# Chain of four attention layers, the last multi-head with group normalisation

A Trainium2 kernel in raw Bass, and a series of changes to it. Each change is traced through the code, then its result is given.

Two pairs of images pass through three single-head attention layers and then a group-normalised layer of eight heads, which is cut into `UNITS` = 8 units of four heads. The sync engine moves images, weights and results (the scalar engine loads two of the weight groups), the tensor engine runs all products into the PSUM tensors `PS`, the scalar engine takes exponents and copies, the vector engine takes maxima, sums and quotients, and the gpsimd engine prepares group factors and splits the row maxima in two parts. In the last layer a unit goes through `stack`, `score3`, `max_rows`, `score_t` and `mix3`, with the matching copies and reductions on the other engines. Every engine has one program, and only counted semaphores such as `exps3`, `aug_out` and `o_out` order one against another. PSUM regions are reused from stage to stage, so many waits protect a bank and carry no data.

## The inputs

The reference program's inputs, by name, type and shape:

~~~text
x: float32 [4, 64, 16, 16]
L0_conv_Wq: float32 [32, 64]
L0_conv_bq: float32 [32]
L0_conv_Wk: float32 [32, 64]
L0_conv_bk: float32 [32]
L0_conv_Wv: float32 [64, 64]
L0_conv_bv: float32 [64]
L1_conv_Wf: float32 [8, 64]
L1_conv_bf: float32 [8]
L1_conv_Wg: float32 [8, 64]
L1_conv_bg: float32 [8]
L1_conv_Wh: float32 [64, 64]
L1_conv_bh: float32 [64]
L1_conv_gamma: float32 [1]
L2_conv_Wq: float32 [64, 64]
L2_conv_Wk: float32 [64, 64]
L2_conv_Wv: float32 [64, 64]
L2_conv_gamma: float32 [1]
L3_conv_gn_w: float32 [64]
L3_conv_gn_b: float32 [64]
L3_conv_qkv_w: float32 [192, 64]
L3_conv_qkv_b: float32 [192]
L3_conv_proj_w: float32 [64, 64]
L3_conv_proj_b: float32 [64]
L3_conv_gproj_w: float32 [64, 64]
L3_conv_gproj_b: float32 [64]
~~~

## The kernel

This version passes the check below. Parts that the changes do not touch are left out, as marked.

~~~python
from contextlib import ExitStack
import numpy as np
import concourse.bass as bass
from concourse import mybir
B, C, N = 4, 64, 256
PAIRS = 2
P = 128
HALF = N // 2
HID0 = 32
HID1 = 8
HEADS, HD = 8, 8
GROUP = 2
KINDS3 = 3
Q_LOW = (2, 3)
K_LOW = (1, 3)
QUAD = 32
MAXROW = KINDS3 * HD
HPG = P // QUAD
EPS = 1e-5
VALUES0 = 4
GROUPS = [
    [("w0", P), ("cols", 16)],
# ... lines 23 to 27 left out
COLS = ["b0", "b1", "bv0", "gamma1", "gamma2", "bq3", "bk3", "ones_rows",
        "gn_w", "gn_b", "proj_b", "gproj_b", "minus_ones_rows", "bv3"]
def places():
    at, where, spans = 0, {}, []
    for group in GROUPS:
        first = at
        for name, width in group:
            where[name] = (at, width)
            at += width
        spans.append((first, at))
    return where, spans, at
def conv_attention_chain(nc: bass.Bass, x: bass.AP, pack: bass.AP, out: bass.AP):
    f32, f32r = mybir.dt.float32, mybir.dt.float32r
    ALU, ACT, AX = mybir.AluOpType, mybir.ActivationFunctionType, mybir.AxisListType
# ... lines 42 to 44 left out
    R = range(PAIRS)
    UNITS = 4 * PAIRS
    with ExitStack() as ctx:
        def sb(name, shape, dt=f32):
            return ctx.enter_context(nc.sbuf_tensor(name, shape, dt))
        def pair_sb(name, shape, dt=f32):
            return [sb(f"{name}{p}", shape, dt) for p in R]
        def pair_sem(name):
            return [ctx.enter_context(nc.semaphore(f"{name}{p}")) for p in R]
        W = sb("W", [P, width])
        def w(name):
            a, n = where[name]
            return W[:, a:a + n]
        def col(name):
            a = where["cols"][0] + COLS.index(name)
            return W[:, a:a + 1]
# ... lines 61 to 65 left out
        X = pair_sb("X", [P, N])
# ... lines 67 to 69 left out
        V = pair_sb("V", [P, 2, P])
        VS = pair_sb("VS", [P, 2, P])
        NM = [[sb(f"NM{p}{b}", [P, 2]) for b in range(2)] for p in R]
        SUM = pair_sb("SUM", [P, 2, 2])
        RS = pair_sb("RS", [P, 2, 2])
        RB = pair_sb("RB", [P, N])
        ATT = pair_sb("ATT", [P, N])
        E = [[sb(f"E{p}{b}", [P, 2, N]) for b in range(2)] for p in R]
        ET = [[sb(f"ET{p}{b}", [P, 2, N]) for b in range(2)] for p in R]
        ST6 = pair_sb("ST6", [P, 6])
        MV = pair_sb("MV", [P, 2])
        GM = pair_sb("GM", [P, 9])
        half_pow = sb("half_pow", [P, 1])
        XN = pair_sb("XN", [P, N])
        QH, QL = pair_sb("QH", [P, N], f32r), pair_sb("QL", [P, N], f32r)
        KH, KL = pair_sb("KH", [P, N], f32r), pair_sb("KL", [P, N], f32r)
        sel = {k: sb(f"sel_{k}", [P, 2, HEADS, QUAD], f32r) for k in ("qh", "ql", "kh", "kl")}
        QKS = [sb(f"QKS{i}", [P, 2, N], f32r) for i in range(4)]
        QSA = [sb(f"QSA{i}", [P, N], f32r) for i in range(2)]
        NM3 = [sb(f"NM3{i}", [P, 2, HPG]) for i in range(2)]
        AUGW = [sb(f"AUGW{i}", [P, 2, P], f32r) for i in range(2)]
        E3 = [sb(f"E3{i}", [P, HPG, 2, N]) for i in range(3)]
        VA = pair_sb("VA", [P, 2, 2, HEADS, QUAD])
        OS = [sb(f"OS{i}", [P, 2, N]) for i in range(2)]
        R3 = [sb(f"R3{i}", [P, 4, HPG]) for i in range(2)]
        ON = pair_sb("ON", [P, 2, 2, C])
        OT = pair_sb("OT", [P, N])
        Y = pair_sb("Y", [P, N])
        PS = [ctx.enter_context(nc.psum_tensor(f"PS{p}", [P, 2048], f32)) for p in R]
# ... lines 99 to 113 left out
        w_loaded = [ctx.enter_context(nc.semaphore(f"w_loaded{g}")) for g in range(len(GROUPS))]
        prep_vector = ctx.enter_context(nc.semaphore("prep_vector"))
        ones_set = ctx.enter_context(nc.semaphore("ones_set"))
        idle_set = ctx.enter_context(nc.semaphore("idle_set"))
        prep_pool = ctx.enter_context(nc.semaphore("prep_pool"))
        q_made, k_made, v_made = pair_sem("q_made"), pair_sem("k_made"), pair_sem("v_made")
        q_out, k_out, v_out = pair_sem("q_out"), pair_sem("k_out"), pair_sem("v_out")
        a2_made = ctx.enter_context(nc.semaphore("a2_made"))
        a2_out = ctx.enter_context(nc.semaphore("a2_out"))
# ... lines 123 to 137 left out
        stacked, stack_out, scores3, maxima3, max_high, max_parts = (
            ctx.enter_context(nc.semaphore(n)) for n in
            ("stacked", "stack_out", "scores3", "maxima3", "max_high", "max_parts"))
        aug_made, aug_out, scores_t, exps3, mixed3 = (
            ctx.enter_context(nc.semaphore(n)) for n in
            ("aug_made", "aug_out", "scores_t", "exps3", "mixed3"))
        o_out, o_out_v, turned3, recips3, on_out = (
            ctx.enter_context(nc.semaphore(n))
            for n in ("o_out", "o_out_v", "turned3", "recips3", "on_out"))
        second_norm = ctx.enter_context(nc.semaphore("second_norm"))
        out_bias_made = ctx.enter_context(nc.semaphore("out_bias_made"))
        back_made, ot_out, proj_made = (
            ctx.enter_context(nc.semaphore(n)) for n in ("back_made", "ot_out", "proj_made"))
        y_out, stored = pair_sem("y_out"), pair_sem("stored")
        def rows_of_maxima(u):
            return AUGW[u % 2][:, :, :].rearrange("q h (j r) -> q h j r", r=QUAD)
        def t_of(u, two):
            return t_late if two == 1 and u >= 6 else t_banks
        def mix_of(u):
            if u == 6:
                return bank_b[0][:, 0:N]
            if u == 7:
                return bank_a[1][:, 0:N]
            return mix_bank[:, 0:N]
        def score_bank(two):
            return (s_low, s_high)[two]
        block = ctx.enter_context(nc.Block())
        @block.sync
        def _(sp):
            for p in R:
                sp.dma_start(X[p][:, :], x_pairs[p]).then_inc(x_loaded[p], 16)
            for g, (a, z) in enumerate(spans):
                if g not in (0, VALUES0):
                    sp.dma_start(W[:, a:z], pack[:, a:z]).then_inc(w_loaded[g], 16)
            for p in R:
                sp.wait_ge(y_out[p], 1)
                sp.dma_start(out_pairs[p], Y[p][:, :]).then_inc(stored[p], 16)
            for p in R:
                sp.wait_ge(stored[p], 16)
        ZEROED = 2 * PAIRS + len(sel) + 1
        PREPARED = ZEROED + PAIRS + 1 + 2 * KINDS3
        @block.gpsimd
        def _(pool):
# ... lines 181 to 199 left out
            def group_rstd(p):
                pool.wait_ge(stat[p], (5, 6)[p])
                pool.tensor_tensor(GM[p][:, 3:4], GM[p][:, 2:3], half_pow[:, :], ALU.pow)\
                    .then_inc(rstd[p], 1)
            def parts_of_maxima(u):
                rows, maxima_u = rows_of_maxima(u), NM3[u % 2][:, :, :]
                pool.wait_ge(maxima3, 2 * u + 2)
                if u >= 2:
                    pool.wait_ge(aug_made, u - 1)
                pool.tensor_copy(rows[:, :, :, MAXROW], maxima_u).then_inc(max_high, 1)
                pool.wait_ge(max_high, u + 1)
                pool.tensor_tensor(rows[:, :, :, MAXROW + 1], maxima_u,
                                   rows[:, :, :, MAXROW].bitcast(f32), ALU.subtract)\
                    .then_inc(max_parts, 1)
            def second_factors():
                m = GM[1]
                pool.wait_ge(rstd[1], 1)
                pool.tensor_tensor(m[:, 4:5], m[:, 3:4], col("gn_w"), ALU.mult)\
                    .then_inc(second_norm, 1)
                pool.wait_ge(second_norm, 1)
                pool.tensor_scalar(m[:, 5:6], m[:, 8:9], m[:, 4:5], col("gn_b"), ALU.mult,
                                   ALU.subtract).then_inc(second_norm, 1)
            def second_normalised():
                m = GM[1]
                pool.wait_ge(second_norm, 2)
                pool.tensor_scalar(m[:, 6:7], MV[1][:, 0:1], m[:, 4:5], m[:, 5:6], ALU.mult,
                                   ALU.subtract).then_inc(second_norm, 1)
                pool.tensor_scalar(XN[1][:, :], X[1][:, :], m[:, 4:5], m[:, 5:6], ALU.mult,
                                   ALU.subtract).then_inc(xn_out[1], 1)
            group_rstd(0)
            group_rstd(1)
            second_factors()
            parts_of_maxima(0)
            second_normalised()
            for u in range(1, UNITS):
                parts_of_maxima(u)
        @block.tensor
        def _(pe):
            def keep_clock(n, bank):
                for _ in range(n):
                    pe.matmul(bank[:, 0:N], idle[:, 0:P], idle[:, :], start=True, stop=True)
            def halves(t, rows, half):
                return t[rows, half * HALF:(half + 1) * HALF]
            def values(layer, tokens, p):
                if layer == 0:
                    pe.wait_ge(w_loaded[VALUES0], 16)
                bank = v3_bank if layer == 3 else bank_c[p][:, 0:N]
                if layer == 3 and p == 1:
                    pe.wait_ge(stat[1], 8)
                for half in range(2):
                    mm = pe.matmul(bank[:, half * P:(half + 1) * P],
                                   tokens[:, half * HALF:(half + 1) * HALF], w(f"wv{layer}"),
                                   start=True, stop=True)
                mm.then_inc(v_made[p], 1)
            def values1(p):
                if p == 0:
                    pe.wait_ge(ones_set, 1)
                for half in range(2):
                    to = bank_c[p][:, N + half * P:N + (half + 1) * P]
                    pe.matmul(to, one_rows[:, :], w("vb1"), start=True, stop=False)
                    mm = pe.matmul(to, X[p][:, half * HALF:(half + 1) * HALF], w("wv1"),
                                   start=False, stop=True)
                mm.then_inc(v_made[p], 1)
            def spread_reciprocals(layer, p):
                pe.wait_ge(recips[p], layer + 1)
                if layer == 0 and p == 1:
                    pe.wait_ge(rows_out[0], 1)
                elif layer == 2:
                    pe.wait_ge(rows_out[1 - p], 1 + p)
                for half in range(2):
                    at = p * N + half * HALF
                    for b in range(2):
                        mm = pe.matmul(bank_d[1][b * C:(b + 1) * C, at:at + HALF],
                                       RS[p][:, b, half:half + 1].broadcast_to([P, C]),
                                       ident, start=True, stop=True)
                mm.then_inc(rows_made[p], 1)
            def project(layer, p):
                if layer == 0:
                    pe.wait_ge(x_loaded[p], 16)
                    if p == 0:
                        pe.wait_ge(w_loaded[0], 16)
                else:
                    if p == 0:
                        pe.wait_ge(w_loaded[layer], 16)
                    pe.wait_ge(x_new[p], layer)
                if layer == 2 and p == 0:
                    pe.wait_ge(a2_out, 1)
                lhs = A2[:, :] if layer == 2 else w(f"w{layer}")
                pe.matmul(bank_a[p][:, 0:N], lhs, X[p][:, :], start=True, stop=True)\
                    .then_inc(q_made[p], 1)
            def query_key_product():
                pe.wait_ge(w_loaded[2], 16)
                pe.matmul(bank_d[0][:, 0:P], w("nq2"), w("nk2"), start=True, stop=True)\
                    .then_inc(a2_made, 1)
            def out_bias_product():
                pe.wait_ge(w_loaded[3], 16)
                pe.matmul(bank_d[0][:, P:P + 1], w("wp3"), col("bv3"), start=True,
                          stop=True).then_inc(out_bias_made, 1)
            def score(layer, p):
                pe.wait_ge(q_out[p], layer + 1)
                if layer < 2:
                    pe.wait_ge(k_out[p], layer + 1)
                lhs = Qs[p]
                rhs = X[p] if layer == 2 else K0s[p]
                size = C if layer == 2 else QUAD
                for half in range(2):
                    for b in range(2):
                        rows = slice(b * size, (b + 1) * size)
                        bank = (bank_a, bank_b)[b][p]
                        mm = pe.matmul(bank[:, half * N:(half + 1) * N], halves(lhs, rows, half),
                                       rhs[rows, :], start=True, stop=True)
                        if half == 1:
                            mm.then_inc(scores[p], 1)
            def turn(layer, b, p):
                bank = (bank_a, bank_b)[b][p]
                pe.wait_ge(exps[p], 2 * layer + b + 1)
                if layer == 0 and p == 0 and b == 0:
                    pe.wait_ge(w_loaded[1], 16)
                for m in range(2):
                    for n in range(2):
                        tp = pe.transpose(bank[:, m * N + n * HALF:m * N + (n + 1) * HALF],
                                          E[p][b][:, n, m * HALF:(m + 1) * HALF], ident)
                tp.then_inc(turned[p], 1)
            def mix(layer, p):
                pe.wait_ge(v_out[p], layer + 1)
                if layer != 1:
                    pe.wait_ge(turned_out[p], layer // 2 + 1)
                    pe.wait_ge(turned_out1[p], layer // 2 + 1)
                lhs, rhs = (VS[p], E[p]) if layer == 1 else (V[p], ET[p])
                for m in range(2):
                    for b in range(2):
                        mm = pe.matmul(bank_c[p][b * C:(b + 1) * C, 0:N],
                                       lhs[:, m, b * C:(b + 1) * C], rhs[b][:, m, :],
                                       start=(m == 0), stop=(m == 1))
                mm.then_inc(mixed[p], 1)
            def group_means(p):
                pe.wait_ge(stat[p], 2)
                if p == 1:
                    pe.wait_ge(v_out[0], 4)
                pe.matmul(mean_banks[p][:, 0:2], w("gavg"), MV[p][:, :], start=True, stop=True)\
                    .then_inc(group_mean[p], 1)
            def project3(p):
                if p == 0:
                    pe.wait_ge(w_loaded[3], 16)
                    pe.wait_ge(stat[0], 8)
                else:
                    pe.wait_ge(second_norm, 3)
                    pe.wait_ge(stack_out, 4)
                pe.matmul(mean_banks[p][:, 0:1], w("wg3"), GM[p][:, 6:7], start=True, stop=True)\
                    .then_inc(gfeat_made[p], 1)
                pe.wait_ge(xn_out[p], 1)
                pe.matmul(k3_banks[p], w("wk3"), XN[p][:, :], start=True, stop=True)\
                    .then_inc(k_made[p], 1)
                pe.matmul(q3_banks[p], w("wq3"), XN[p][:, :], start=True, stop=True)\
                    .then_inc(q_made[p], 1)
            def stack(u):
                p, b, g = u // 4, u // 2 % 2, u % 2
                if u == 0:
                    pe.wait_ge(prep_pool, PREPARED)
                else:
                    pe.wait_ge(stack_out, u)
                if u == 4:
                    pe.wait_ge(q_low[1], 1)
                for i, side, hi, lo, high, low in ((1, "k", KH, KL, k_high, k_low),
                                                   (0, "q", QH, QL, q_high, q_low)):
                    if u % 4 == 0:
                        pe.wait_ge(high[p], 1)
                        pe.wait_ge(low[p], 1)
                    for part, t in (("h", hi), ("l", lo)):
                        lhs = sel[side + part][:, b, g * HPG:(g + 1) * HPG, :]
                        mm = pe.matmul(stack_bank[:, i * N:(i + 1) * N],
                                       lhs.rearrange("c h r -> c (h r)"), t[p][:, :],
                                       start=(part == "h"), stop=(part == "l"))
                mm.then_inc(stacked, 1)
            def score3(u, two):
                pe.wait_ge(stack_out, u + 1)
                if u > 0:
                    pe.wait_ge(maxima3, 2 * u - 1 + two)
                elif two == 1:
                    pe.wait_ge(x_new[1], 3)
                bank = score_bank(two)
                for half in range(2):
                    for j in (2 * two, 2 * two + 1):
                        rows = slice(j * QUAD, j * QUAD + MAXROW)
                        at = (j % 2) * 2 * N + half * N
                        mm = pe.matmul(bank[:, at:at + N],
                                       QKS[u % 4][rows, 0, half * HALF:(half + 1) * HALF],
                                       QKS[u % 4][rows, 1, :], start=True, stop=True)
                mm.then_inc(scores3, 1)
            def max_rows(u):
                pe.wait_ge(max_parts, u + 1)
                if u == 1:
                    pe.wait_ge(stat[1], 8)
                elif u == 2:
                    pe.wait_ge(v_out[1], 4)
                elif u > 2:
                    pe.wait_ge(o_out, u - 2)
                for half in range(2):
                    mm = pe.matmul(row_bank[:, half * HALF:(half + 1) * HALF],
                                   AUGW[u % 2][:, half, :], ident_r[:, :], start=True, stop=True)
                mm.then_inc(aug_made, 1)
            def score_t(u, two):
                pe.wait_ge(aug_out, u + 1)
                if u == 0 and two == 0:
                    pe.wait_ge(turned_out[1], 2)
                    pe.wait_ge(turned_out1[1], 2)
                elif u == 6 and two == 1:
                    pe.wait_ge(maxima3, 2 * UNITS)
                elif u == 7:
                    pe.wait_ge(exps3, 13 + two)
                else:
                    pe.wait_ge(exps3, 2 * u + two)
                for m in range(2):
                    for j in (2 * two, 2 * two + 1):
                        rows = slice(j * QUAD, (j + 1) * QUAD)
                        at = (j % 2) * 2 * N + m * N
                        mm = pe.matmul(t_of(u, two)[:, at:at + N],
                                       QKS[u % 4][rows, 1, m * HALF:(m + 1) * HALF],
                                       QSA[u % 2][rows, :], start=True, stop=True)
                mm.then_inc(scores_t, 1)
            def mix3(u):
                p, b, g = u // 4, u // 2 % 2, u % 2
                pe.wait_ge(exps3, 2 * u + 2)
                pe.wait_ge(v_out[p], 4)
                if u < 6:
                    pe.wait_ge(aug_out, u + 3)
                if 0 < u < 6:
                    pe.wait_ge(o_out, u)
                if u == 6:
                    pe.wait_ge(maxima3, 2 * UNITS - 1)
                for m in range(2):
                    for j in range(HPG):
                        mm = pe.matmul(mix_of(u)[j * QUAD:(j + 1) * QUAD, :],
                                       VA[p][:, m, b, g * HPG + j, :], E3[u % 3][:, j, m, :],
                                       start=(m == 0), stop=(m == 1))
                mm.then_inc(mixed3, 1)
            def turn3(batch, groups, n):
                if n != 4:
                    pe.wait_ge(o_out, (2, 4, 5, 0, 6)[n - 1])
                if n in (3, 4):
                    pe.wait_ge(o_out_v, n - 2)
                if n in (3, 5):
                    pe.wait_ge(on_out, n - 1)
                if n == 1:
                    pe.wait_ge(stack_out, UNITS)
                if n == 2:
                    pe.wait_ge(maxima3, 2 * UNITS - 1)
                if n == 4:
                    pe.wait_ge(exps3, 15)
                bank = (stack_bank, turn_bank, turn_bank, turn_late)[batch]
                for g in groups:
                    for half in range(2):
                        at = (2 * g + half) * P
                        tp = pe.transpose(bank[:, at:at + P],
                                          OS[batch % 2][:, g, half * HALF:(half + 1) * HALF], ident)
                tp.then_inc(turned3, 1)
            def back3(p):
                pe.wait_ge(on_out, (2, 5)[p])
                bank = (stack_bank, back_late)[p]
                if p == 1:
                    pe.wait_ge(exps3, 2 * UNITS)
                for half in range(2):
                    tp = pe.transpose(bank[:, half * HALF:(half + 1) * HALF],
                                      ON[p][:, half, :, :].rearrange("q b c -> q (b c)"), ident)
                tp.then_inc(back_made, 1)
            def out3(p):
                pe.wait_ge(ot_out, p + 1)
                bank = (stack_bank, back_late)[p]
                pe.matmul(bank[:, 0:N], w("wp3"), OT[p][:, :], start=True, stop=True)\
                    .then_inc(proj_made, 1)
            pe.wait_ge(idle_set, 1)
            keep_clock(9, bank_d[0])
            project(0, 0)
            project(0, 1)
            score(0, 0)
            keep_clock(2, bank_d[0])
            score(0, 1)
            values(0, X[0], 0)
            values(0, X[1], 1)
            keep_clock(4, bank_d[0])
            turn(0, 0, 0)
            turn(0, 1, 0)
            spread_reciprocals(0, 0)
            mix(0, 0)
            query_key_product()
            turn(0, 0, 1)
            project(1, 0)
            turn(0, 1, 1)
            spread_reciprocals(0, 1)
# ... lines 489 to 511 left out
            spread_reciprocals(2, 1)
            keep_clock(6, bank_b[0])
            project3(0)
            mix(2, 1)
            stack(0)
            values(3, XN[0], 0)
            score3(0, 0)
            score3(0, 1)
            stack(1)
            group_means(1)
            keep_clock(4, bank_b[1])
            score3(1, 0)
            stack(2)
            keep_clock(6, bank_b[1])
            score3(1, 1)
            max_rows(0)
            stack(3)
            keep_clock(2, bank_b[1])
            score_t(0, 0)
            score3(2, 0)
            project3(1)
            score3(2, 1)
            score_t(0, 1)
            max_rows(1)
            values(3, XN[1], 1)
            score_t(1, 0)
            score3(3, 0)
            score3(3, 1)
            max_rows(2)
            stack(4)
            score_t(1, 1)
            mix3(0)
            score_t(2, 0)
            score3(4, 0)
            score3(4, 1)
            max_rows(3)
            stack(5)
            score_t(2, 1)
            mix3(1)
            score_t(3, 0)
            score3(5, 0)
            score3(5, 1)
            max_rows(4)
            stack(6)
            score_t(3, 1)
            mix3(2)
            score_t(4, 0)
            score3(6, 0)
            score3(6, 1)
            max_rows(5)
            stack(7)
            score_t(4, 1)
            mix3(3)
            score_t(5, 0)
            score3(7, 0)
            score3(7, 1)
            max_rows(6)
            turn3(0, (0, 1), 1)
            score_t(5, 1)
            mix3(4)
            score_t(6, 0)
            score_t(6, 1)
            max_rows(7)
            turn3(1, (0, 1), 2)
            score_t(7, 0)
            mix3(5)
            score_t(7, 1)
            mix3(6)
            turn3(2, (0, 1), 3)
            turn3(3, (0,), 4)
            mix3(7)
            back3(0)
            pe.wait_ge(exps3, 2 * UNITS)
            turn3(3, (1,), 5)
            out3(0)
            keep_clock(2, spare_late)
            back3(1)
            keep_clock(3, spare_late)
            out3(1)
        @block.scalar
        def _(act):
            def queries(layer, p):
                if layer == 0 and p == 0:
                    act.wait_ge(w_loaded[0], 16)
                act.wait_ge(q_made[p], layer + 1)
                if layer < 2:
                    rows = slice(0, 2 * HID0)
                    act.activation(Qs[p][rows, :], bank_a[p][rows, 0:N], ACT.Identity,
                                   bias=col(f"b{layer}")[rows, :]).then_inc(q_out[p], 1)
                else:
                    act.activation(Qs[p][:, :], bank_a[p][:, 0:N], ACT.Copy).then_inc(q_out[p], 1)
            def product_out():
                act.wait_ge(a2_made, 1)
                act.activation(A2[:, :], bank_d[0][:, 0:P], ACT.Copy).then_inc(a2_out, 1)
            def values_copy(layer, p):
                act.wait_ge(v_made[p], layer + 1)
                act.activation(V[p][:, :, :].rearrange("t h c -> t (h c)"), bank_c[p][:, 0:N],
                               ACT.Copy).then_inc(v_out[p], 1)
            def exponents(layer, b, p):
                bank = (bank_a, bank_b)[b][p]
                act.wait_ge(maxima[p], 2 * layer + b + 1)
                for half in range(2):
                    e = act.activation(E[p][b][:, half, :], bank[:, half * N:(half + 1) * N],
                                       ACT.Exp, bias=NM[p][b][:, half:half + 1],
                                       accum_out=SUM[p][:, b, half:half + 1])
                e.then_inc(exps[p], 1)
            def reciprocals_copy(layer, p):
                act.wait_ge(rows_made[p], layer // 2 + 1)
                act.activation(RB[p][:, :], bank_d[1][:, p * N:(p + 1) * N], ACT.Copy)\
                    .then_inc(rows_out[p], 1)
            def turned_copy(layer, p):
                act.wait_ge(turned[p], 2 * (layer // 2) + 1)
                act.activation(ET[p][0][:, :, :].rearrange("m h n -> m (h n)"), bank_a[p][:, :],
                               ACT.Copy).then_inc(turned_out[p], 1)
            def high_parts(p):
                act.wait_ge(k_made[p], 1)
                act.wait_ge(stat[p], (9, 7)[p])
                if p == 1:
                    act.wait_ge(q_made[1], 4)
                act.activation(KH[p][:, :], k3_banks[p], ACT.Identity, bias=GM[p][:, 2:3])\
                    .then_inc(k_high[p], 1)
                act.wait_ge(q_made[p], 4)
                act.activation(QH[p][:, :], q3_banks[p], ACT.Identity, bias=col("bq3"))\
                    .then_inc(q_high[p], 1)
            def values3(p):
                act.wait_ge(v_made[p], 4)
                if p == 0:
                    act.wait_ge(prep_pool, PREPARED)
                else:
                    act.wait_ge(aug_out, 2)
                act.activation(VA[p].rearrange("t h b e r -> t (h b) e r")[:, :, :, 0:HD],
                               v3_bank.rearrange("t (x e d) -> t x e d", e=HEADS, d=HD),
                               ACT.Copy).then_inc(v_out[p], 1)
            def stack_copy(u):
                act.wait_ge(stacked, u + 1)
                if u >= 4:
                    act.wait_ge(scores_t, 2 * u - 6)
                act.activation(QKS[u % 4][:, :, :].rearrange("r i n -> r (i n)"), stack_bank[:, :],
                               ACT.Identity, bias=col("ones_rows")).then_inc(stack_out, 1)
            def exps_t(u, two):
                act.wait_ge(scores_t, 2 * u + two + 1)
                if u >= 3:
                    act.wait_ge(mixed3, u - 2)
                act.activation(
                    E3[u % 3][:, 2 * two:2 * two + 2, :, :].rearrange("k j m q -> k (j m q)"),
                    t_of(u, two)[:, :], ACT.Exp, scale=float(HD) ** -0.5).then_inc(exps3, 1)
            def o_copy(u):
                act.wait_ge(mixed3, u + 1)
                if u >= 4:
                    act.wait_ge(turned3, u // 2 - 1)
                act.activation(OS[u // 2 % 2][:, u % 2, :], mix_of(u), ACT.Copy).then_inc(o_out, 1)
            def ot_copy(p):
                act.wait_ge(back_made, p + 1)
                act.activation(OT[p][:, :], (stack_bank, back_late)[p][:, 0:N], ACT.Copy)\
                    .then_inc(ot_out, 1)
            for g in (0, VALUES0):
                a, z = spans[g]
                act.dma_start(W[:, a:z], pack[:, a:z]).then_inc(w_loaded[g], 16)
            act.preload_act_table(ACT.Exp)
            queries(0, 0)
            queries(0, 1)
# ... lines 673 to 703 left out
            values3(0)
            stack_copy(1)
            stack_copy(2)
            stack_copy(3)
            exps_t(0, 0)
            high_parts(1)
            exps_t(0, 1)
            values3(1)
            exps_t(1, 0)
            stack_copy(4)
            exps_t(1, 1)
            o_copy(0)
            exps_t(2, 0)
            stack_copy(5)
            exps_t(2, 1)
            o_copy(1)
            exps_t(3, 0)
            stack_copy(6)
            exps_t(3, 1)
            o_copy(2)
            exps_t(4, 0)
            stack_copy(7)
            exps_t(4, 1)
            o_copy(3)
            exps_t(5, 0)
            exps_t(5, 1)
            o_copy(4)
            exps_t(6, 0)
            exps_t(6, 1)
# ... lines 733 to 738 left out
        def _(dve):
            dve.memset(idle[:, :].bitcast(f32), 0.0).then_inc(idle_set, 1)
            dve.wait_ge(w_loaded[0], 16)
            for i, name in enumerate(("bk3", "proj_b")):
                dve.scalar_tensor_tensor(feature_bias[:, i:i + 1], col("gproj_b"), 0.1, col(name),
                                         ALU.mult, ALU.add).then_inc(prep_vector, 1)
            def keys(layer, p):
                rows = slice(2 * HID0, 4 * HID0)
                dve.wait_ge(q_made[p], layer + 1)
                dve.tensor_scalar(K0s[p][:, :], bank_a[p][rows, 0:N], col(f"b{layer}")[rows, :],
                                  None, ALU.add).then_inc(k_out[p], 1)
            def row_maxima(layer, b, p):
                bank = (bank_a, bank_b)[b][p]
                dve.wait_ge(scores[p], 2 * layer + b + 1)
                dve.tensor_reduce(NM[p][b][:, :], bank.rearrange("r (h c) -> r h c", h=2), AX.X,
                                  ALU.max, negate=True).then_inc(maxima[p], 1)
            def reciprocals(layer, p):
                dve.wait_ge(exps[p], 2 * layer + 2)
                dve.reciprocal(RS[p][:, :, :], SUM[p][:, :, :]).then_inc(recips[p], 1)
            def scale_values(p):
                dve.wait_ge(v_made[p], 2)
                dve.wait_ge(recips[p], 2)
                dve.tensor_tensor(
                    VS[p].rearrange("t h (b c) -> t h b c", b=2),
                    bank_c[p][:, N:2 * N].rearrange("t (h b c) -> t h b c", h=2, b=2),
                    RS[p].rearrange("t b h -> t h b").unsqueeze(3).broadcast_to([P, 2, 2, C]),
                    ALU.mult).then_inc(v_out[p], 1)
            def turned_copy(layer, p):
                dve.wait_ge(turned[p], 2 * (layer // 2) + 2)
                dve.tensor_copy(ET[p][1][:, :, :].rearrange("m h n -> m (h n)"), bank_b[p][:, :])\
                    .then_inc(turned_out1[p], 1)
# ... lines 770 to 783 left out
            def small(p, n, ins):
                ins.then_inc(stat[p], 1)
                dve.wait_ge(stat[p], n)
            def statistics(p):
                dve.wait_ge(x_new[p], 3)
                small(p, 1, dve.bn_stats(ST6[p][:, :], X[p][:, :]))
                small(p, 2, dve.bn_aggr(MV[p][:, :], ST6[p][:, :]))
            def group_variance(p):
                m = GM[p]
                dve.wait_ge(group_mean[p], 1)
                if p == 1:
                    dve.tensor_copy(m[:, 8:9], mean_banks[1][:, 0:1]).then_inc(stat[1], 1)
                dve.tensor_tensor(m[:, 0:1], MV[p][:, 0:1], mean_banks[p][:, 0:1], ALU.subtract)\
                    .then_inc(stat[p], 1)
                small(p, 4 + p, dve.tensor_scalar(m[:, 7:8], mean_banks[p][:, 1:2], EPS, None,
                                                  ALU.add))
                small(p, 5 + p, dve.scalar_tensor_tensor(m[:, 2:3], m[:, 0:1], m[:, 0:1], m[:, 7:8],
                                                     ALU.mult, ALU.add))
            def normalise():
                p, m = 0, GM[0]
                dve.wait_ge(rstd[p], 1)
                small(p, 6, dve.tensor_tensor(m[:, 4:5], m[:, 3:4], col("gn_w"), ALU.mult))
                small(p, 7, dve.scalar_tensor_tensor(m[:, 5:6], mean_banks[p][:, 0:1], m[:, 4:5],
                                                     col("gn_b"), ALU.mult, ALU.subtract))
                dve.scalar_tensor_tensor(m[:, 6:7], MV[p][:, 0:1], m[:, 4:5], m[:, 5:6],
                                         ALU.mult, ALU.subtract).then_inc(stat[p], 1)
                dve.tensor_scalar(XN[p][:, :], X[p][:, :], m[:, 4:5], m[:, 5:6], ALU.mult,
                                  ALU.subtract).then_inc(xn_out[p], 1)
            def out_bias():
                dve.wait_ge(out_bias_made, 1)
                dve.wait_ge(prep_vector, 2)
                dve.tensor_tensor(feature_bias[:, 1:2], bank_d[0][:, P:P + 1],
                                  feature_bias[:, 1:2], ALU.add).then_inc(prep_vector, 1)
            def global_feature(p):
                m = GM[p]
                dve.wait_ge(gfeat_made[p], 1)
                if p == 0:
                    dve.wait_ge(prep_vector, 3)
                for column, i in ((2, 0), (1, 1)):
                    dve.scalar_tensor_tensor(m[:, column:column + 1], mean_banks[p][:, 0:1], 0.1,
                                             feature_bias[:, i:i + 1], ALU.mult, ALU.add)\
                        .then_inc(stat[p], 1)
            def low_queries(p):
                dve.wait_ge(q_high[p], 1)
                dve.scalar_tensor_tensor(QL[p][:, :], q3_banks[p], col("bq3"),
                                         QH[p][:, :].bitcast(f32), ALU.add, ALU.subtract)\
                    .then_inc(q_low[p], 1)
            def low_keys(p):
                dve.wait_ge(k_high[p], 1)
                if p == 1:
                    dve.wait_ge(q_high[1], 1)
                dve.scalar_tensor_tensor(KL[p][:, :], k3_banks[p], GM[p][:, 2:3],
                                         KH[p][:, :].bitcast(f32), ALU.add, ALU.subtract)\
                    .then_inc(k_low[p], 1)
            def maxima_of(u, two):
                dve.wait_ge(scores3, 2 * u + two + 1)
                if u >= 2:
                    dve.wait_ge(max_parts, u - 1)
                to = NM3[u % 2][:, :, 2 * two:2 * two + 2].rearrange("q h j -> q j h")
                dve.tensor_reduce(to, score_bank(two).rearrange("q (j h k) -> q j h k", j=2, h=2),
                                  AX.X, ALU.max, negate=True).then_inc(maxima3, 1)
            def add_max_rows(u):
                dve.wait_ge(aug_made, u + 1)
                if u == 1:
                    dve.wait_ge(v_made[1], 4)
                if u >= 2:
                    dve.wait_ge(scores_t, 2 * u - 2)
                dve.scalar_tensor_tensor(QSA[u % 2][:, :], row_bank, col("minus_ones_rows"),
                                         QKS[u % 4][:, 0, :].bitcast(f32), ALU.add, ALU.add)\
                    .then_inc(aug_out, 1)
            def o_copy_v(u):
                dve.wait_ge(mixed3, u + 1)
                dve.wait_ge(turned3, u // 2 - 1)
                dve.tensor_copy(OS[u // 2 % 2][:, u % 2, :], mix_of(u)).then_inc(o_out_v, 1)
            def divide3(batch, groups, n):
# ... lines 859 to 862 left out
                src = bank.rearrange("q (x j r) -> q x j r", x=4, r=QUAD)[:, for_groups]
                dve.reciprocal(R3[batch % 2][:, for_groups, :], src[:, :, :, HD]).then_inc(recips3, 1)
                dve.wait_ge(recips3, n)
                for g in groups:
# ... lines 867 to 873 left out
            def result(p):
                dve.wait_ge(proj_made, p + 1)
                dve.scalar_tensor_tensor(Y[p][:, :], (stack_bank, back_late)[p][:, 0:N],
                                         GM[p][:, 1:2], X[p][:, :], ALU.add, ALU.add)\
                    .then_inc(y_out[p], 1)
# ... lines 879 to 919 left out
            statistics(1)
            maxima_of(0, 0)
            group_variance(1)
            maxima_of(0, 1)
            maxima_of(1, 0)
            add_max_rows(0)
            maxima_of(1, 1)
            global_feature(1)
            maxima_of(2, 0)
            maxima_of(2, 1)
            add_max_rows(1)
            low_keys(1)
            low_queries(1)
            maxima_of(3, 0)
            add_max_rows(2)
            maxima_of(3, 1)
            maxima_of(4, 0)
            add_max_rows(3)
            maxima_of(4, 1)
            maxima_of(5, 0)
            add_max_rows(4)
            maxima_of(5, 1)
            maxima_of(6, 0)
            add_max_rows(5)
            maxima_of(6, 1)
            maxima_of(7, 0)
# ... lines 946 to 957 left out
def packed(i):
    where, _, width = places()
    pack = np.zeros((P, width), np.float32)
    def put(name, t):
        a, n = where[name]
        pack[:t.shape[0], a:a + t.shape[1]] = t
    def both(name, wt):
        a, _ = where[name]
        for b in range(2):
            pack[b * C:(b + 1) * C, a + b * C:a + b * C + wt.shape[1]] = wt
    def column(name, v):
        pack[:, where["cols"][0] + COLS.index(name)] = v
# ... lines 970 to 989 left out
    pack[0:1, where["vb1"][0]:where["vb1"][0] + P] = np.tile(i["L1_conv_bh"], 2)
    column("b0", np.concatenate([np.tile(i["L0_conv_bq"], 2), np.tile(i["L0_conv_bk"], 2)]))
# ... lines 992 to 995 left out
    column("bv0", np.tile(i["L0_conv_bv"], 2))
    column("gamma1", i["L1_conv_gamma"][0])
    column("gamma2", i["L2_conv_gamma"][0])
    column("bq3", np.tile(qkv_b[0:C], 2))
    column("bk3", np.tile(qkv_b[C:2 * C], 2))
    column("bv3", np.tile(qkv_b[2 * C:], 2))
    for name, v in (("gn_w", i["L3_conv_gn_w"]), ("gn_b", i["L3_conv_gn_b"]),
                    ("proj_b", i["L3_conv_proj_b"]), ("gproj_b", i["L3_conv_gproj_b"])):
        column(name, np.tile(v, 2))
# ... lines 1005 to 1011 left out
def kernel(**inputs):
    import concourse.bacc as bacc
    from concourse.bass_utils import run_bass_kernel_spmd
    inputs = {k: np.asarray(v) for k, v in inputs.items()}
    arrays = {"x": np.ascontiguousarray(inputs["x"]), "pack": packed(inputs)}
    nc = bacc.Bacc("TRN2", target_bir_lowering=False, num_devices=1)
    args = [nc.dram_tensor(n, a.shape, mybir.dt.from_np(a.dtype), kind="ExternalInput").ap()
            for n, a in arrays.items()]
    args.append(nc.dram_tensor("out", (B, C, 16, 16), mybir.dt.float32, kind="ExternalOutput").ap())
    conv_attention_chain(nc, *args)
    return run_bass_kernel_spmd(nc, [arrays], core_ids=[0]).results[0]["out"]
~~~

## The check

Each version is built for the chip and then run in the instruction-level simulator with its race detector on. The run must end, and the outputs must be finite and agree with the reference within bounds. A version can fail by a data race (a PSUM bank conflict among them), a semaphore race, a deadlock, NaN or inf, wrong values, a read of memory that it has not written, or a refusal by the build. The simulator fills memory that was never written with NaN and refuses most reads of bytes that still belong to an earlier tile.

## Change 1, to the kernel above

~~~diff
--- before.py
+++ after.py
@@ -409,17 +409,15 @@
                     pe.wait_ge(exps3, 13 + two)
                 else:
                     pe.wait_ge(exps3, 2 * u + two)
-                for m in range(2):
-                    for j in (2 * two, 2 * two + 1):
-                        rows = slice(j * QUAD, (j + 1) * QUAD)
-                        at = (j % 2) * 2 * N + m * N
-                        mm = pe.matmul(t_of(u, two)[:, at:at + N],
-                                       QKS[u % 4][rows, 1, m * HALF:(m + 1) * HALF],
-                                       QSA[u % 2][rows, :], start=True, stop=True)
+                for j in range(HPG):
+                    rows = slice(j * QUAD, (j + 1) * QUAD)
+                    mm = pe.matmul(t_of(u, two)[:, j * N:(j + 1) * N],
+                                   QKS[u % 4][rows, 1, two * HALF:(two + 1) * HALF],
+                                   QSA[u % 2][rows, :], start=True, stop=True)
                 mm.then_inc(scores_t, 1)
             def mix3(u):
                 p, b, g = u // 4, u // 2 % 2, u % 2
-                pe.wait_ge(exps3, 2 * u + 2)
+                pe.wait_ge(exps3, 2 * u + 1)
                 pe.wait_ge(v_out[p], 4)
                 if u < 6:
                     pe.wait_ge(aug_out, u + 3)
@@ -428,6 +426,7 @@
                 if u == 6:
                     pe.wait_ge(maxima3, 2 * UNITS - 1)
                 for m in range(2):
+                    pe.wait_ge(exps3, 2 * u + 1 + m)
                     for j in range(HPG):
                         mm = pe.matmul(mix_of(u)[j * QUAD:(j + 1) * QUAD, :],
                                        VA[p][:, m, b, g * HPG + j, :], E3[u % 3][:, j, m, :],
@@ -653,8 +652,8 @@
                 if u >= 3:
                     act.wait_ge(mixed3, u - 2)
                 act.activation(
-                    E3[u % 3][:, 2 * two:2 * two + 2, :, :].rearrange("k j m q -> k (j m q)"),
-                    t_of(u, two)[:, :], ACT.Exp, scale=float(HD) ** -0.5).then_inc(exps3, 1)
+                    E3[u % 3][:, :, two, :], t_of(u, two).rearrange("k (j q) -> k j q", j=HPG),
+                    ACT.Exp, scale=float(HD) ** -0.5).then_inc(exps3, 1)
             def o_copy(u):
                 act.wait_ge(mixed3, u + 1)
                 if u >= 4:
~~~

The change makes each `score_t` call compute one token half for all four heads, has `exps_t` write that half of `E3`, and makes `mix3` wait on `exps3` per half. Two things are to be checked: whether `score_t` matmuls from different row quadrants may safely share a PSUM bank of `t_of`, and whether each `exps3` count in `mix3` covers the `E3` half then read.

`score_t` now runs `for j in range(HPG)`, so one call issues four matmuls whose operands begin at partitions 0, 32, 64 and 96, which are four row tiles of the array. Head j goes to columns `j * N:(j + 1) * N`, 256 fp32 or 1 KiB, on all 128 output partitions. A bank holds 512 fp32 columns, so heads 0 and 1 share the first bank of `t_of`. The old `at = (j % 2) * 2 * N + m * N` gave each head 512 columns of its own. No wait separates the four, and the Trainium skill's page "PSUM — Partial Sum Buffer" says different row tiles may not access one bank at the same time. Row tiles do run concurrently.

`exps_t(u, 0)` brings `exps3` to 2u + 1 after writing half 0 of `E3`, and `exps_t(u, 1)` to 2u + 2 after half 1. `pe.wait_ge(exps3, 2 * u + 1 + m)` asks for exactly those counts, so the second place holds.

`score_t(0, 0)` precedes every `mix3`; its head 1 matmul writes the bank head 0 is still writing, a data race.

Verdict: it fails with a data race.

Result: the version failed with a data race.

~~~text
PsumBankConflict: PSUM bank conflict (core 0): PE WRITE(PS1) and the earlier PE WRITE(PS1) both use PSUM bank 4, partitions 0-31, and nothing orders them: the earlier instruction is PE instruction #199 and engine PE is only synchronized with PE instructions through #192. PSUM collision: two Tensor Engine matmuls from different row tiles (stationary operands at SBUF partitions 0 and 32, tiling mode 32x128) write the same PSUM bank quadrant (partitions 0-127 and 0-127) without ordering. The PE array runs different row tiles of one tiling mode concurrently; on trn2 this is NRT error 1004 (PSUM_COLLISION) at 4 or more fp32 columns per matmul and silently wrong sums at 1-2 columns. Order the two with a semaphore wait, or put them on different banks. (neuron-cc's scheduler fences such pairs, in a pass concourse does not run; Tile serializes the accesses to each PSUM bank.)
[cut]
~~~

## Change 2, to the kernel above

~~~diff
--- before.py
+++ after.py
@@ -422,8 +422,10 @@
                 pe.wait_ge(exps3, 2 * u + 2)
                 pe.wait_ge(v_out[p], 4)
                 if u < 6:
-                    pe.wait_ge(aug_out, u + 3)
-                if 0 < u < 6:
+                    pe.wait_ge(aug_out, u + (3 if u else 2))
+                if u == 0:
+                    pe.wait_ge(v_out[1], 4)
+                elif u < 6:
                     pe.wait_ge(o_out, u)
                 if u == 6:
                     pe.wait_ge(maxima3, 2 * UNITS - 1)
@@ -467,6 +469,13 @@
                 bank = (stack_bank, back_late)[p]
                 pe.matmul(bank[:, 0:N], w("wp3"), OT[p][:, :], start=True, stop=True)\
                     .then_inc(proj_made, 1)
+            def project_second():
+                pe.wait_ge(stack_out, 4)
+                pe.wait_ge(xn_out[1], 1)
+                pe.matmul(k3_banks[1], w("wk3"), XN[1][:, :], start=True, stop=True)\
+                    .then_inc(k_made[1], 1)
+                pe.matmul(q3_banks[1], w("wq3"), XN[1][:, :], start=True, stop=True)\
+                    .then_inc(q_made[1], 1)
             pe.wait_ge(idle_set, 1)
             keep_clock(9, bank_d[0])
             project(0, 0)
@@ -550,24 +559,24 @@
             mix3(1)
             score_t(3, 0)
             score3(5, 0)
+            stack(6)
+            max_rows(4)
+            score_t(3, 1)
             score3(5, 1)
-            max_rows(4)
-            stack(6)
-            score_t(3, 1)
             mix3(2)
             score_t(4, 0)
             score3(6, 0)
+            stack(7)
+            max_rows(5)
+            score_t(4, 1)
             score3(6, 1)
-            max_rows(5)
-            stack(7)
-            score_t(4, 1)
             mix3(3)
             score_t(5, 0)
             score3(7, 0)
+            turn3(0, (0, 1), 1)
+            max_rows(6)
+            score_t(5, 1)
             score3(7, 1)
-            max_rows(6)
-            turn3(0, (0, 1), 1)
-            score_t(5, 1)
             mix3(4)
             score_t(6, 0)
             score_t(6, 1)
@@ -578,8 +587,8 @@
             score_t(7, 1)
             mix3(6)
             turn3(2, (0, 1), 3)
+            mix3(7)
             turn3(3, (0,), 4)
-            mix3(7)
             back3(0)
             pe.wait_ge(exps3, 2 * UNITS)
             turn3(3, (1,), 5)
~~~

The change alters the waits of `mix3(0)`, defines `project_second`, and reorders `stack`, `max_rows`, `score_t`, `score3`, `turn3` and `mix3(7)` in the tensor stream. Two things are to be checked: whether every wait in the reordered tensor stream can be met by work issued before it, and whether `mix3(0)` writes `mix_bank` only when no engine is reading `row_bank` in the same PSUM bank.

`stack(6)` and `stack(7)` wait for `stack_out` at 6 and 7. `stack_copy(5)` follows `exps_t(2, 0)` and `stack_copy(6)` follows `exps_t(3, 0)`; their sources `score_t(2, 0)` and `score_t(3, 0)` are already issued. `turn3(0, (0, 1), 1)` needs `stack_out` 8, from `stack(7)` above it, and `mix3(7)` needs `exps3` 16, fed by the sixteenth `score_t`, also above. The reordered waits can be met.

`mix3(0)` now waits for `aug_out` at `u + (3 if u else 2)` = 2. `max_rows(2)` is issued before it and writes `row_bank`; `add_max_rows(2)` waits for `aug_made` 3, reads `row_bank` on 128 partitions, and only then makes `aug_out` 3. The tensor waits in between are `stack_out` 4 and the high and low parts of pair 1 in `stack(4)`, of which the vector engine raises `k_low[1]` and `q_low[1]` ahead of `add_max_rows(2)`, then `aug_out` 2 and `exps3` 3 in `score_t(1, 1)`, and `exps3` 2, `v_out` and `aug_out` 2 in `mix3(0)`. None covers that read.

The Trainium skill's page "PSUM — Partial Sum Buffer" counts two engines in one bank and quadrant as a collision even on disjoint columns. The waits of `max_rows` for `o_out` and of `mix3` for `aug_out` carry no data, which marks `row_bank` and `mix_bank` as one bank, so this is a data race.

Verdict: it fails with a data race.

Result: the version failed with a data race.

~~~text
PsumBankConflict: PSUM bank conflict (core 0): PE WRITE(PS0) and the earlier DVE READ(PS0) both use PSUM bank 2, partitions 0-31, and nothing orders them: the earlier instruction is DVE instruction #75 and engine PE is only synchronized with DVE instructions through #73. Two engines may not access one 2048-byte PSUM bank within the same 32-partition quadrant at the same time, reads included and whether or not their bytes overlap (here partitions 0-127 on DVE and 0-31 on PE): the bank is one single-ported RAM per partition and the hardware does not arbitrate. On trn2 the NEFF runs to completion and NRT reports TRAINIUM_NC_ERROR_TYPE_PSUM_COLLISION (NRT_EXEC_COMPLETED_WITH_ERR, code 1004), a colliding read can return corrupted data and a colliding Activation or DVE write is mostly dropped; measured for every pairing of a PE write, an Activation read or write and a DVE read or write in one block, clean across quadrants and across banks. Order the two with a semaphore wait, or put them on different banks. (neuron-cc's scheduler fences such pairs, in a pass concourse does not run; Tile serializes the accesses to each PSUM bank.)
[cut]
~~~

## Change 3, to the kernel above

~~~diff
--- before.py
+++ after.py
@@ -238,6 +238,11 @@
             def keep_clock(n, bank):
                 for _ in range(n):
                     pe.matmul(bank[:, 0:N], idle[:, 0:P], idle[:, :], start=True, stop=True)
+            def idle_rows():
+                for r, bank in ((2, bank_d[0]), (3, bank_d[1])):
+                    rows = slice(r * QUAD, (r + 1) * QUAD)
+                    pe.matmul(bank[:, 0:N], idle[rows, 0:P].bitcast(f32),
+                              idle[rows, :].bitcast(f32), start=True, stop=True)
             def halves(t, rows, half):
                 return t[rows, half * HALF:(half + 1) * HALF]
             def values(layer, tokens, p):
@@ -310,6 +315,8 @@
                                        rhs[rows, :], start=True, stop=True)
                         if half == 1:
                             mm.then_inc(scores[p], 1)
+                    if layer == 0:
+                        idle_rows()
             def turn(layer, b, p):
                 bank = (bank_a, bank_b)[b][p]
                 pe.wait_ge(exps[p], 2 * layer + b + 1)
@@ -344,9 +351,10 @@
                     pe.wait_ge(stat[0], 8)
                 else:
                     pe.wait_ge(second_norm, 3)
-                    pe.wait_ge(stack_out, 4)
                 pe.matmul(mean_banks[p][:, 0:1], w("wg3"), GM[p][:, 6:7], start=True, stop=True)\
                     .then_inc(gfeat_made[p], 1)
+                if p == 1:
+                    return
                 pe.wait_ge(xn_out[p], 1)
                 pe.matmul(k3_banks[p], w("wk3"), XN[p][:, :], start=True, stop=True)\
                     .then_inc(k_made[p], 1)
@@ -409,17 +417,15 @@
                     pe.wait_ge(exps3, 13 + two)
                 else:
                     pe.wait_ge(exps3, 2 * u + two)
-                for m in range(2):
-                    for j in (2 * two, 2 * two + 1):
-                        rows = slice(j * QUAD, (j + 1) * QUAD)
-                        at = (j % 2) * 2 * N + m * N
-                        mm = pe.matmul(t_of(u, two)[:, at:at + N],
-                                       QKS[u % 4][rows, 1, m * HALF:(m + 1) * HALF],
-                                       QSA[u % 2][rows, :], start=True, stop=True)
+                for j in range(HPG):
+                    rows = slice(j * QUAD, (j + 1) * QUAD)
+                    mm = pe.matmul(t_of(u, two)[:, j * N:(j + 1) * N],
+                                   QKS[u % 4][rows, 1, two * HALF:(two + 1) * HALF],
+                                   QSA[u % 2][rows, :], start=True, stop=True)
                 mm.then_inc(scores_t, 1)
             def mix3(u):
                 p, b, g = u // 4, u // 2 % 2, u % 2
-                pe.wait_ge(exps3, 2 * u + 2)
+                pe.wait_ge(exps3, 2 * u + 1)
                 pe.wait_ge(v_out[p], 4)
                 if u < 6:
                     pe.wait_ge(aug_out, u + 3)
@@ -428,6 +434,7 @@
                 if u == 6:
                     pe.wait_ge(maxima3, 2 * UNITS - 1)
                 for m in range(2):
+                    pe.wait_ge(exps3, 2 * u + 1 + m)
                     for j in range(HPG):
                         mm = pe.matmul(mix_of(u)[j * QUAD:(j + 1) * QUAD, :],
                                        VA[p][:, m, b, g * HPG + j, :], E3[u % 3][:, j, m, :],
@@ -653,8 +660,8 @@
                 if u >= 3:
                     act.wait_ge(mixed3, u - 2)
                 act.activation(
-                    E3[u % 3][:, 2 * two:2 * two + 2, :, :].rearrange("k j m q -> k (j m q)"),
-                    t_of(u, two)[:, :], ACT.Exp, scale=float(HD) ** -0.5).then_inc(exps3, 1)
+                    E3[u % 3][:, :, two, :], t_of(u, two).rearrange("k (j q) -> k j q", j=HPG),
+                    ACT.Exp, scale=float(HD) ** -0.5).then_inc(exps3, 1)
             def o_copy(u):
                 act.wait_ge(mixed3, u + 1)
                 if u >= 4:
~~~

The change adds `idle_rows` to layer 0 of `score`, makes `project3(1)` return after its first matmul, and regroups `score_t`, `exps_t` and `mix3` by token half. Two things are to be checked: whether `score_t` matmuls from different row quadrants may safely share a PSUM bank, and whether `k_made[1]` and `q_made[1]` reach the counts that `high_parts(1)` awaits.

One `score_t` call now issues a matmul for each `j` in `range(HPG)`. Its `rows` start at partition `j * QUAD`, so the four come from four row tiles, and each writes 128 partitions by `N` = 256 fp32 columns at `j * N`. Two such blocks make 2 KiB, one PSUM bank, so heads 0 and 1 write the same bank on the same partitions. Only the last matmul carries an increment and no wait lies between them. Row tiles execute concurrently, and PSUM does not arbitrate between them.

With `if p == 1: return`, `project3(1)` ends after its `gfeat_made` increment, ahead of `.then_inc(k_made[p], 1)` and `.then_inc(q_made[p], 1)`. `high_parts(1)` waits for `k_made[1]` 1 and `q_made[1]` 4, while `project` supplies one `q_made[1]` per layer 0 to 2, hence 3. The scalar engine would stop there, ahead of `exps_t(0, 1)`, and `score_t(1, 0)` would wait for `exps3` 2 for ever.

That second fault comes later: `score_t(0, 0)` stands before `project3(1)` in the tensor stream, so its first two matmuls already race.

Verdict: it fails with a data race.

Result: the version failed with a data race.

~~~text
PsumBankConflict: PSUM bank conflict (core 0): PE WRITE(PS1) and the earlier PE WRITE(PS1) both use PSUM bank 4, partitions 0-31, and nothing orders them: the earlier instruction is PE instruction #207 and engine PE is only synchronized with PE instructions through #200. PSUM collision: two Tensor Engine matmuls from different row tiles (stationary operands at SBUF partitions 0 and 32, tiling mode 32x128) write the same PSUM bank quadrant (partitions 0-127 and 0-127) without ordering. The PE array runs different row tiles of one tiling mode concurrently; on trn2 this is NRT error 1004 (PSUM_COLLISION) at 4 or more fp32 columns per matmul and silently wrong sums at 1-2 columns. Order the two with a semaphore wait, or put them on different banks. (neuron-cc's scheduler fences such pairs, in a pass concourse does not run; Tile serializes the accesses to each PSUM bank.)
[cut]
~~~

## Change 4, to the kernel above

~~~diff
--- before.py
+++ after.py
@@ -238,6 +238,11 @@
             def keep_clock(n, bank):
                 for _ in range(n):
                     pe.matmul(bank[:, 0:N], idle[:, 0:P], idle[:, :], start=True, stop=True)
+            def idle_rows():
+                for r, bank in ((2, bank_d[0]), (3, bank_d[1])):
+                    rows = slice(r * QUAD, (r + 1) * QUAD)
+                    pe.matmul(bank[:, 0:N], idle[rows, 0:P].bitcast(f32),
+                              idle[rows, :].bitcast(f32), start=True, stop=True)
             def halves(t, rows, half):
                 return t[rows, half * HALF:(half + 1) * HALF]
             def values(layer, tokens, p):
@@ -310,6 +315,8 @@
                                        rhs[rows, :], start=True, stop=True)
                         if half == 1:
                             mm.then_inc(scores[p], 1)
+                    if layer == 0:
+                        idle_rows()
             def turn(layer, b, p):
                 bank = (bank_a, bank_b)[b][p]
                 pe.wait_ge(exps[p], 2 * layer + b + 1)
@@ -344,9 +351,10 @@
                     pe.wait_ge(stat[0], 8)
                 else:
                     pe.wait_ge(second_norm, 3)
-                    pe.wait_ge(stack_out, 4)
                 pe.matmul(mean_banks[p][:, 0:1], w("wg3"), GM[p][:, 6:7], start=True, stop=True)\
                     .then_inc(gfeat_made[p], 1)
+                if p == 1:
+                    return
                 pe.wait_ge(xn_out[p], 1)
                 pe.matmul(k3_banks[p], w("wk3"), XN[p][:, :], start=True, stop=True)\
                     .then_inc(k_made[p], 1)
@@ -391,7 +399,7 @@
                 if u == 1:
                     pe.wait_ge(stat[1], 8)
                 elif u == 2:
-                    pe.wait_ge(v_out[1], 4)
+                    pe.wait_ge(o_out, 1)
                 elif u > 2:
                     pe.wait_ge(o_out, u - 2)
                 for half in range(2):
@@ -422,8 +430,10 @@
                 pe.wait_ge(exps3, 2 * u + 2)
                 pe.wait_ge(v_out[p], 4)
                 if u < 6:
-                    pe.wait_ge(aug_out, u + 3)
-                if 0 < u < 6:
+                    pe.wait_ge(aug_out, u + (3 if u else 2))
+                if u == 0:
+                    pe.wait_ge(v_out[1], 4)
+                elif u < 6:
                     pe.wait_ge(o_out, u)
                 if u == 6:
                     pe.wait_ge(maxima3, 2 * UNITS - 1)
@@ -467,16 +477,23 @@
                 bank = (stack_bank, back_late)[p]
                 pe.matmul(bank[:, 0:N], w("wp3"), OT[p][:, :], start=True, stop=True)\
                     .then_inc(proj_made, 1)
+            def project_second():
+                pe.wait_ge(stack_out, 4)
+                pe.wait_ge(xn_out[1], 1)
+                pe.matmul(k3_banks[1], w("wk3"), XN[1][:, :], start=True, stop=True)\
+                    .then_inc(k_made[1], 1)
+                pe.matmul(q3_banks[1], w("wq3"), XN[1][:, :], start=True, stop=True)\
+                    .then_inc(q_made[1], 1)
             pe.wait_ge(idle_set, 1)
             keep_clock(9, bank_d[0])
             project(0, 0)
             project(0, 1)
+            keep_clock(1, bank_d[0])
             score(0, 0)
-            keep_clock(2, bank_d[0])
             score(0, 1)
             values(0, X[0], 0)
             values(0, X[1], 1)
-            keep_clock(4, bank_d[0])
+            keep_clock(3, bank_d[0])
             turn(0, 0, 0)
             turn(0, 1, 0)
             spread_reciprocals(0, 0)
@@ -522,31 +539,32 @@
             keep_clock(4, bank_b[1])
             score3(1, 0)
             stack(2)
-            keep_clock(6, bank_b[1])
+            keep_clock(4, bank_b[1])
             score3(1, 1)
+            keep_clock(2, bank_b[1])
             max_rows(0)
             stack(3)
-            keep_clock(2, bank_b[1])
             score_t(0, 0)
             score3(2, 0)
             project3(1)
-            score3(2, 1)
+            project_second()
             score_t(0, 1)
             max_rows(1)
+            score3(2, 1)
             values(3, XN[1], 1)
             score_t(1, 0)
             score3(3, 0)
+            mix3(0)
+            score_t(1, 1)
             score3(3, 1)
             max_rows(2)
             stack(4)
-            score_t(1, 1)
-            mix3(0)
             score_t(2, 0)
             score3(4, 0)
+            stack(5)
+            max_rows(3)
+            score_t(2, 1)
             score3(4, 1)
-            max_rows(3)
-            stack(5)
-            score_t(2, 1)
             mix3(1)
             score_t(3, 0)
             score3(5, 0)
@@ -578,8 +596,8 @@
             score_t(7, 1)
             mix3(6)
             turn3(2, (0, 1), 3)
+            mix3(7)
             turn3(3, (0,), 4)
-            mix3(7)
             back3(0)
             pe.wait_ge(exps3, 2 * UNITS)
             turn3(3, (1,), 5)
@@ -710,9 +728,9 @@
             exps_t(0, 1)
             values3(1)
             exps_t(1, 0)
+            o_copy(0)
+            exps_t(1, 1)
             stack_copy(4)
-            exps_t(1, 1)
-            o_copy(0)
             exps_t(2, 0)
             stack_copy(5)
             exps_t(2, 1)
@@ -926,8 +944,8 @@
             maxima_of(1, 1)
             global_feature(1)
             maxima_of(2, 0)
+            add_max_rows(1)
             maxima_of(2, 1)
-            add_max_rows(1)
             low_keys(1)
             low_queries(1)
             maxima_of(3, 0)
~~~

The change adds `idle_rows`, splits `project_second` from `project3(1)`, alters waits in `max_rows(2)` and `mix3(0)`, and reorders calls on three engines. Two things are to be checked: whether `mix3(0)` and `max_rows(2)` write their shared PSUM bank only after its earlier contents are read, and whether every wait in the new tensor, scalar and vector orders can be met.

The tensor stream now uses the shared bank in the order `max_rows(1)`, `values(3, XN[1], 1)`, `mix3(0)`, `max_rows(2)`. `mix3(0)` waits for `aug_out` 2, raised once `add_max_rows(1)` has read `row_bank`, and for `v_out[1]` 4, raised once `values3(1)` has read `v3_bank`. `max_rows(2)` waits for `o_out` 1, raised once `o_copy(0)` has read `mix_bank`, and `add_max_rows(2)` waits for `aug_made` 3 behind it. Every earlier content is read first.

`high_parts(1)` gets `k_made[1]` 1 and `q_made[1]` 4 from `project_second()`, which keeps the `stack_out` 4 wait ahead of the write into `k3_banks[1]`. `add_max_rows(1)` needs `v_made[1]` 4; ahead of that matmul, `score3(2, 1)` needs `maxima3` 4, from `maxima_of(1, 1)`, which runs earlier. Before `mix3(0)`, `score3(3, 0)` needs `maxima3` 5, from `maxima_of(2, 0)`. `o_copy(0)` needs only `mix3(0)`, and `score_t(1, 1)` needs `exps3` 3, from `exps_t(1, 0)` ahead of `o_copy(0)`. `stack_copy(4)` follows with `stack(4)` issued. `max_rows(3)` needs `max_parts` 4, fed by `score3(3, 1)`, and `mix3(1)` needs `aug_out` 4, fed by `max_rows(3)`. `mix3(7)`, moved ahead of `turn3(3, (0,), 4)`, needs `exps3` 16, and all sixteen `score_t` calls stand before it. `idle_rows` adds no wait and writes `bank_d`, which is rewritten with `start=True` before `product_out` and `reciprocals_copy` read it. No circle closes.

Verdict: it passes the check.

Result: the version passed the check.

## Change 5, on top of change 4

~~~diff
--- before.py
+++ after.py
@@ -238,11 +238,6 @@
             def keep_clock(n, bank):
                 for _ in range(n):
                     pe.matmul(bank[:, 0:N], idle[:, 0:P], idle[:, :], start=True, stop=True)
-            def idle_rows():
-                for r, bank in ((2, bank_d[0]), (3, bank_d[1])):
-                    rows = slice(r * QUAD, (r + 1) * QUAD)
-                    pe.matmul(bank[:, 0:N], idle[rows, 0:P].bitcast(f32),
-                              idle[rows, :].bitcast(f32), start=True, stop=True)
             def halves(t, rows, half):
                 return t[rows, half * HALF:(half + 1) * HALF]
             def values(layer, tokens, p):
@@ -315,8 +310,6 @@
                                        rhs[rows, :], start=True, stop=True)
                         if half == 1:
                             mm.then_inc(scores[p], 1)
-                    if layer == 0:
-                        idle_rows()
             def turn(layer, b, p):
                 bank = (bank_a, bank_b)[b][p]
                 pe.wait_ge(exps[p], 2 * layer + b + 1)
@@ -417,27 +410,24 @@
                     pe.wait_ge(exps3, 13 + two)
                 else:
                     pe.wait_ge(exps3, 2 * u + two)
-                for m in range(2):
-                    for j in (2 * two, 2 * two + 1):
-                        rows = slice(j * QUAD, (j + 1) * QUAD)
-                        at = (j % 2) * 2 * N + m * N
-                        mm = pe.matmul(t_of(u, two)[:, at:at + N],
-                                       QKS[u % 4][rows, 1, m * HALF:(m + 1) * HALF],
-                                       QSA[u % 2][rows, :], start=True, stop=True)
+                for j in range(HPG):
+                    rows = slice(j * QUAD, (j + 1) * QUAD)
+                    mm = pe.matmul(t_of(u, two)[:, j * N:(j + 1) * N],
+                                   QKS[u % 4][rows, 1, two * HALF:(two + 1) * HALF],
+                                   QSA[u % 2][rows, :], start=True, stop=True)
                 mm.then_inc(scores_t, 1)
             def mix3(u):
                 p, b, g = u // 4, u // 2 % 2, u % 2
-                pe.wait_ge(exps3, 2 * u + 2)
+                pe.wait_ge(exps3, 2 * u + 1)
                 pe.wait_ge(v_out[p], 4)
                 if u < 6:
-                    pe.wait_ge(aug_out, u + (3 if u else 2))
-                if u == 0:
-                    pe.wait_ge(v_out[1], 4)
-                elif u < 6:
+                    pe.wait_ge(aug_out, u + 3)
+                if 0 < u < 6:
                     pe.wait_ge(o_out, u)
                 if u == 6:
                     pe.wait_ge(maxima3, 2 * UNITS - 1)
                 for m in range(2):
+                    pe.wait_ge(exps3, 2 * u + 1 + m)
                     for j in range(HPG):
                         mm = pe.matmul(mix_of(u)[j * QUAD:(j + 1) * QUAD, :],
                                        VA[p][:, m, b, g * HPG + j, :], E3[u % 3][:, j, m, :],
@@ -596,8 +586,8 @@
             score_t(7, 1)
             mix3(6)
             turn3(2, (0, 1), 3)
+            turn3(3, (0,), 4)
             mix3(7)
-            turn3(3, (0,), 4)
             back3(0)
             pe.wait_ge(exps3, 2 * UNITS)
             turn3(3, (1,), 5)
@@ -671,8 +661,8 @@
                 if u >= 3:
                     act.wait_ge(mixed3, u - 2)
                 act.activation(
-                    E3[u % 3][:, 2 * two:2 * two + 2, :, :].rearrange("k j m q -> k (j m q)"),
-                    t_of(u, two)[:, :], ACT.Exp, scale=float(HD) ** -0.5).then_inc(exps3, 1)
+                    E3[u % 3][:, :, two, :], t_of(u, two).rearrange("k (j q) -> k j q", j=HPG),
+                    ACT.Exp, scale=float(HD) ** -0.5).then_inc(exps3, 1)
             def o_copy(u):
                 act.wait_ge(mixed3, u + 1)
                 if u >= 4:
@@ -728,9 +718,9 @@
             exps_t(0, 1)
             values3(1)
             exps_t(1, 0)
+            stack_copy(4)
+            exps_t(1, 1)
             o_copy(0)
-            exps_t(1, 1)
-            stack_copy(4)
             exps_t(2, 0)
             stack_copy(5)
             exps_t(2, 1)
@@ -944,8 +934,8 @@
             maxima_of(1, 1)
             global_feature(1)
             maxima_of(2, 0)
+            maxima_of(2, 1)
             add_max_rows(1)
-            maxima_of(2, 1)
             low_keys(1)
             low_queries(1)
             maxima_of(3, 0)
~~~

The change removes `idle_rows`, regroups `score_t`, `exps_t` and `mix3` by token half, restores earlier `mix3` waits, and restores earlier call orders in all three streams. Two things are to be checked: whether the `aug_out` count awaited by `mix3(0)` is reachable from tensor work issued before it, and whether `stack_copy(4)` can complete ahead of `o_copy(0)` on the scalar engine.

`mix3(0)` waits for `aug_out` at `u + 3` = 3. The third increment is made by `add_max_rows(2)`, which waits for `aug_made` 3 from `max_rows(2)`. Here the tensor stream keeps the order of the version it starts from, `mix3(0)`, `score_t(1, 1)`, `score3(3, 1)`, `max_rows(2)`, so `aug_out` stops at 2 and the wait is unreachable.

On the scalar engine `stack_copy(4)` waits for `stacked` 5 from `stack(4)`, issued after `max_rows(2)`. That call waits for `o_out` 1 from `o_copy(0)`, which now stands behind `stack_copy(4)`: another circle.

Both would stop the kernel, yet `score_t(0, 0)` is issued well before `mix3(0)`. Its loop `for j in range(HPG)` takes operands from partitions 0, 32, 64 and 96, four row tiles, and puts head j at `j * N:(j + 1) * N`. Each block is 256 fp32 columns on 128 partitions, so heads 0 and 1 fill one 2 KiB bank. With no wait between them, the two matmuls run concurrently from different row tiles into the same bank and partitions. The data race comes first.

Verdict: it fails with a data race.

Result: the version failed with a data race.

~~~text
PsumBankConflict: PSUM bank conflict (core 0): PE WRITE(PS1) and the earlier PE WRITE(PS1) both use PSUM bank 4, partitions 0-31, and nothing orders them: the earlier instruction is PE instruction #195 and engine PE is only synchronized with PE instructions through #190. PSUM collision: two Tensor Engine matmuls from different row tiles (stationary operands at SBUF partitions 0 and 32, tiling mode 32x128) write the same PSUM bank quadrant (partitions 0-127 and 0-127) without ordering. The PE array runs different row tiles of one tiling mode concurrently; on trn2 this is NRT error 1004 (PSUM_COLLISION) at 4 or more fp32 columns per matmul and silently wrong sums at 1-2 columns. Order the two with a semaphore wait, or put them on different banks. (neuron-cc's scheduler fences such pairs, in a pass concourse does not run; Tile serializes the accesses to each PSUM bank.)
[cut]
~~~

## Change 6, to the kernel above

~~~diff
--- before.py
+++ after.py
@@ -238,6 +238,11 @@
             def keep_clock(n, bank):
                 for _ in range(n):
                     pe.matmul(bank[:, 0:N], idle[:, 0:P], idle[:, :], start=True, stop=True)
+            def idle_rows():
+                for r, bank in ((2, bank_d[0]), (3, bank_d[1])):
+                    rows = slice(r * QUAD, (r + 1) * QUAD)
+                    pe.matmul(bank[:, 0:N], idle[rows, 0:P].bitcast(f32),
+                              idle[rows, :].bitcast(f32), start=True, stop=True)
             def halves(t, rows, half):
                 return t[rows, half * HALF:(half + 1) * HALF]
             def values(layer, tokens, p):
@@ -310,6 +315,8 @@
                                        rhs[rows, :], start=True, stop=True)
                         if half == 1:
                             mm.then_inc(scores[p], 1)
+                    if layer == 0:
+                        idle_rows()
             def turn(layer, b, p):
                 bank = (bank_a, bank_b)[b][p]
                 pe.wait_ge(exps[p], 2 * layer + b + 1)
~~~

The change defines `idle_rows`, two matmuls on 32-row slices of `idle` into `bank_d[0]` and `bank_d[1]`, and calls it after each half in layer 0 of `score`. Two things are to be checked: whether `bank_d[0]` and `bank_d[1]` hold nothing still needed when `idle_rows` writes them, and whether the `idle` slices, bitcast to `f32`, are initialised and legal matmul operands.

In layer 0 `score` reads rows 0-31 for `bank_a[p]` and rows 32-63 for `bank_b[p]`. `idle_rows` reads rows 64-95 for `bank_d[0]` and rows 96-127 for `bank_d[1]`. `bank_a[p]`, `bank_b[p]` and `bank_d[1]` are each used over 2 * `N` = 512 fp32 columns, a whole bank, and the kernel's own `keep_clock(4, bank_d[0])` writes `bank_d[0]` with no wait for the readers of the scores, so `bank_d[0]` lies in no score bank and the four row tiles go to four banks. The earlier content of `bank_d[0]` is the unread product of `keep_clock`. `spread_reciprocals(0, 0)` and `query_key_product` write the two banks with `start=True` after `score(0, 1)`, and their readers wait for `rows_made` and `a2_made`. The Trainium skill's page "TensorE: Matmul & The Clock Gate" has matmuls complete in program order, so nothing needed is overwritten or being read.

`dve.memset(idle[:, :].bitcast(f32), 0.0)` fills all of `idle` through the same f32 view and raises `idle_set`; the tensor stream opens with `pe.wait_ge(idle_set, 1)`. The slices start at partitions 64 and 96, allowed row positions, with 128 stationary and 256 moving columns, inside the limit of 512. The products are zero, and `scores` keeps its increments on the score matmuls.

Verdict: it passes the check.

Result: the version passed the check.
